# A change to a kernel

A Trainium2 kernel in Tile. Each change is traced through the code before it is run; then its result is given, and at the end why.

## The inputs

The reference program's inputs, by name, type and shape:

~~~text
x: float32 [2708, 256]
adj: float32 [2708, 2708]
L0_gnn_W: float32 [256, 256]
L0_gnn_B: float32 [256]
L0_ffn_Wg: float32 [256, 8]
L0_ffn_bg: float32 [8]
L0_ffn_W1: float32 [8, 256, 1024]
L0_ffn_b1: float32 [8, 1024]
L0_ffn_W2: float32 [8, 1024, 256]
L0_ffn_b2: float32 [8, 256]
L1_gnn_W: float32 [256, 256]
L1_gnn_b: float32 [256]
L1_ffn_W1: float32 [256, 1024]
L1_ffn_b1: float32 [1024]
L1_ffn_Wg: float32 [1024, 8]
L1_ffn_bg: float32 [8]
L1_ffn_Wd: float32 [8, 1024, 256]
L1_ffn_bd: float32 [8, 256]
L2_gnn_W: float32 [256, 256]
L2_gnn_attn_src: float32 [1, 256]
L2_gnn_attn_dst: float32 [1, 256]
L2_ffn_Wr: float32 [256, 8]
L2_ffn_br: float32 [8]
L2_ffn_W1: float32 [8, 256, 512]
L2_ffn_b1: float32 [8, 512]
L2_ffn_W2: float32 [8, 512, 256]
L2_ffn_b2: float32 [8, 256]
L2_ffn_gamma: float32 [256]
L2_ffn_beta: float32 [256]
L3_gnn_W: float32 [256, 256]
L3_gnn_a_l: float32 [4, 64]
L3_gnn_a_r: float32 [4, 64]
L3_ffn_weight: float32 [256, 256]
L3_ffn_bias: float32 [256]
~~~

## The kernel

This version passes the check below. Parts that the changes do not touch are left out, as marked.

~~~python
from contextlib import ExitStack
import concourse.bass as bass
import concourse.tile as tile
from concourse import mybir
from concourse.masks import make_identity
from concourse._compat import with_exitstack
F32 = mybir.dt.float32
U8 = mybir.dt.uint8
I32 = mybir.dt.int32
AF = mybir.ActivationFunctionType
ALU = mybir.AluOpType
AX = mybir.AxisListType
P = 128
N = 2708
D = 256
DC = D // P
E = 8
NT = (N + P - 1) // P
W = 512
GROUPS = [range(0, 9), range(9, 18), range(18, NT)]
GMAX = max(len(q) for q in GROUPS)
CHUNKS = [(c, min(W, N - c)) for c in range(0, N, W)]
EPS = 1e-5
BIG = 1e30
def rows(t):
    return min(P, N - t * P)
def tiles_of(c0, w):
    return [(t, t * P - c0, rows(t)) for t in range(c0 // P, (c0 + w + P - 1) // P)]
@with_exitstack
def adj_ffn4(ctx: ExitStack, tc: tile.TileContext, a: dict, out: bass.AP):
    nc = tc.nc
    v, s, g, te = nc.vector, nc.scalar, nc.gpsimd, nc.tensor
    const = ctx.enter_context(tc.tile_pool(name="const", bufs=1))
    work = ctx.enter_context(tc.tile_pool(name="work", bufs=3))
    small = ctx.enter_context(tc.tile_pool(name="small", bufs=3))
    pools = {}
    def psum_pool(stack, tmp, acc):
        pools["psum"] = stack.enter_context(
            tc.tile_pool(name="psum", bufs=1, space=bass.MemoryType.PSUM))
        pools["tmp"], pools["acc"] = tmp, acc
    def ps_tmp():
        return pools["psum"].tile([P, W], F32, tag="tmp", name="ps_tmp", bufs=pools["tmp"])
    def ps_acc():
        return pools["psum"].tile([P, W], F32, tag="acc", name="ps_acc", bufs=pools["acc"])
    ident = const.tile([P, P], F32, name="ident")
# ... lines 46 to 52 left out
    rev = const.tile([P, 1, E], F32, name="rev")
# ... lines 54 to 58 left out
    def row_bc(pool, name, n):
        ap = a[name]
        t = pool.tile([P, n], F32, name=name)
        g.dma_start(t, bass.AP(tensor=ap.tensor, offset=ap.offset, ap=[[0, P], [1, n]]))
        return t
    def mat(pool, name, n):
        t = pool.tile([P, DC, n], F32, name=name)
        g.dma_start(t, a[name].rearrange("(c p) n -> p c n", p=P))
        return t
    pinned = []
    def pin(last=None):
        pinned.append(tc.keep_in_program_order(
            s.preload_act_table_set("natural_log_exp_and_others")))
        if last is not None:
            tc.add_manual_dep(pinned[-1].ins, last, mybir.DependencyInfo(
                mybir.DependencyClass.NoSync, mybir.DependencyReason.DATA), reason="table")
    def lnexp(out, in_, func, **kw):
        i = s.activation(out, in_, func, **kw)
        tc.add_manual_dep(i.ins, pinned[-1].ins.name, mybir.DependencyInfo(
            mybir.DependencyClass.NoSync, mybir.DependencyReason.DATA), reason="table")
# ... lines 79 to 115 stand in the diff
        return mv, rsqrt(small, var, G)
    def norm_to(dst, t, i, st):
        v.tensor_scalar(dst, x[: rows(t), t, :], st[0][: rows(t), i, 0:1],
                        st[1][: rows(t), i : i + 1], op0=ALU.subtract, op1=ALU.mult)
    def turn_to(xT, xn, r):
        p = ps_tmp()
        for c in range(DC):
            te.transpose(p[:, c * P : c * P + r], xn[:, c * P : (c + 1) * P], ident[:r, :r])
        s.copy(xT, p[:, : DC * P].rearrange("p (c t) -> p c t", c=DC)[:, :, :r])
    def norm_project(pool, groups, w_sb, emit):
        for tiles in groups:
            st = stats(tiles)
            for i, t in enumerate(tiles):
                r = rows(t)
                xn = work.tile([P, D], F32, name="xn")[:r]
                norm_to(xn, t, i, st)
                xT = pool.tile([P, DC, P], F32, name="xT", bufs=3)
                turn_to(xT[:, :, :r], xn, r)
                p = ps_tmp()
                for c in range(DC):
                    te.matmul(p[:r, :D], lhsT=xT[:, c, :r], rhs=w_sb[:, c, :],
                              start=(c == 0), stop=(c == DC - 1))
                emit(t, r, p[:r, :D])
    def banks(tiles):
# ... lines 140 to 164 stand in the diff
        c = gt.tile([P, nt, E], F32, name="g_c", tag=f"g_c{nt}")
        v.tensor_tensor(c, vals, mx.to_broadcast([P, nt, E]), ALU.is_ge)
        v.tensor_tensor(c, c, rev.to_broadcast([P, nt, E]), ALU.mult)
        cm = gt.tile([P, nt, 1], F32, name="g_cm", tag=f"g_cm{nt}")
        v.tensor_reduce(cm, c, AX.X, ALU.max)
        oh = gt.tile([P, nt, E], F32, name="g_oh", tag=f"g_oh{nt}")
        v.tensor_tensor(oh, c, cm.to_broadcast([P, nt, E]), ALU.is_equal)
        return oh, mx
# ... lines 173 to 183 left out
    def top2_weights(gt, w, vals, nt):
        oh1, v1 = first_max(gt, vals, nt)
        rest = gt.tile([P, nt, E], F32, name="g_rest", tag=f"g_rest{nt}")
# ... lines 187 to 191 left out
        w1 = gt.tile([P, nt, 1], F32, name="g_w1", tag=f"g_w1{nt}")
        v.tensor_scalar(w1, e2, 1.0, None, op0=ALU.add)
# ... lines 194 to 197 left out
        o2 = gt.tile([P, nt, E], F32, name="g_o2", tag=f"g_o2{nt}")
        v.tensor_tensor(o2, oh2, e2.to_broadcast([P, nt, E]), ALU.mult)
        v.tensor_tensor(w, o1, o2, ALU.add)
        return (oh1, w1), (oh2, e2)
    def hidden(hT, xnT, w1, b1, c0, w, HC):
        for f in range(HC):
            p = ps_tmp()
            for c in range(DC):
# ... lines 206 to 258 stand in the diff
            v.tensor_copy(m, hot[0])
        else:
            v.tensor_tensor(m, hot[0], hot[1], ALU.add)
        if last_rows < P:
            v.tensor_tensor(m[:, G - 1, :], m[:, G - 1, :], tail_ok.to_broadcast([P, E]), ALU.mult)
        q = ps_tmp()
        flat = m.rearrange("p g e -> p (g e)")
        te.matmul(q[:, : G * E], lhsT=before, rhs=flat, start=True, stop=True)
# ... lines 267 to 270 left out
        base = pool.tile([P, G + 1, E], F32, name="r_base")
# ... lines 272 to 284 left out
        at = pool.tile([P, G, len(hot)], F32, name="r_at")
        for k, oh in enumerate(hot):
            v.tensor_tensor(m, oh, pos, ALU.mult)
            v.tensor_reduce(at[:, :, k : k + 1], m, AX.X, ALU.add)
        ix = pool.tile([P, G, len(hot)], I32, name="r_ix")
        v.tensor_copy(ix, at)
        return ix
    def blocks(pool, known, NB, B):
        M = B // P
# ... lines 294 to 304 left out
        hot = pool.tile([P, NB, E], F32, name="b_hot")
# ... lines 306 to 318 left out
        first = of(nb[:, :, 0], "b_first")
# ... lines 320 to 330 left out
        for i, (start, held) in enumerate(known[:-1]):
# ... lines 332 to 345 left out
        ix = pool.tile([P, NB, M], I32, name="b_ix")
# ... lines 347 to 366 left out
    B = 2 * P
    XW = D + 2
# ... lines 369 to 373 left out
            wT = pool.tile([E, P], F32, name="wT", bufs=3)
# ... lines 375 to 379 left out
        HC = 1024 // P
        ei, ix, used = blocks(pool, known, NB, B)
# ... lines 382 to 427 left out
                q = pools["psum"].tile([P, 2, D], F32, name="yacc", bufs=2)
# ... lines 429 to 439 left out
    g.iota(count, pattern=[[1, 64]], base=0, channel_multiplier=0,
           allow_small_or_imprecise_dtypes=True)
# ... lines 442 to 444 left out
    g.iota(lane, pattern=[[P, 2]], base=0, channel_multiplier=1,
           allow_small_or_imprecise_dtypes=True)
    tail_ok = const.tile([P, 1], F32, name="tail_ok")
    v.tensor_scalar(tail_ok, lane[:, 0:1], float(rows(NT - 1)), None, op0=ALU.is_lt)
    before = const.tile([P, P], F32, name="before")
    v.memset(before, 1.0)
    g.affine_select(before, before, pattern=[[1, P]], compare_op=ALU.is_gt, fill=0.0, base=0,
                    channel_multiplier=-1)
# ... lines 453 to 462 left out
    with tc.tile_pool(name="t0", bufs=1) as tp, tc.tile_pool(name="g0", bufs=3) as gp:
        w_sb = mat(tp, "L0_gnn_W", D)
        b_bc = row_bc(tp, "L0_gnn_B", D)
        wg = mat(tp, "L0_ffn_Wg", E)
        bg = row_bc(tp, "L0_ffn_bg", E)
        b2 = tp.tile([E, D], F32, name="b2")
        g.dma_start(b2, a["L0_ffn_b2"])
        choice = tp.tile([P, NT, 2], I32, name="choice")
        g.iota(choice, pattern=[[2 * P, NT], [1, 2]], base=0, channel_multiplier=2)
# ... lines 472 to 476 left out
        def send(tiles):
            G = len(tiles)
            t0 = tiles[0]
            st = stats(tiles)
            xr = gp.tile([P, G, 2, XW], F32, name="xr", tag=f"xr{G}", bufs=1)
            lg = gp.tile([P, G, E], F32, name="lg", bufs=1)
# ... lines 483 to 487 left out
                xT = gp.tile([P, DC, P], F32, name="xT", bufs=3)
# ... lines 489 to 494 left out
            wd = gp.tile([P, G, E], F32, name="wd", bufs=1)
# ... lines 496 to 505 left out
        with ExitStack() as sums:
# ... lines 507 to 509 left out
            for tiles in GROUPS:
                G = len(tiles)
                own = [(t, (t - tiles[0]) * P, rows(t)) for t in tiles]
                c0, w = tiles[0] * P, own[-1][1] + own[-1][2]
                pairs = banks(tiles)
                acc = [gsum.tile([P, 2, D], F32, name="acc2", bufs=(GMAX + 1) // 2) for _ in pairs]
                for j in range(NT):
# ... lines 517 to 522 left out
                    wt = gp.tile([P, GMAX * P], F32, name="wt", bufs=4)[:r, :w]
# ... lines 524 to 526 left out
                    for p, pair in zip(acc, pairs):
                        for n in pair:
                            _, k, q = own[n]
                            te.matmul(p[:q, n - pair[0], :], lhsT=wt[:, k : k + q],
                                      rhs=msg[:r, j, :], start=(j == 0 and n == pair[0]),
                                      stop=(j == NT - 1 and n == pair[-1]))
                for p, pair in zip(acc, pairs):
                    t, m, q = own[pair[0]][0], len(pair), own[pair[-1]][2]
                    v.tensor_tensor(x[:q, t : t + m, :], x[:q, t : t + m, :], p[:q, :m, :], ALU.add)
                send(tiles)
# ... lines 537 to 542 stand in the diff
        def weights0(e):
            wa = hp.tile([P, 2048 + 8], F32, name="wa", bufs=3)
            nc.sync.dma_start(wa, a["L0_ffn_W1b"][bass.ds(e, 1)].rearrange("e p n -> p (e n)"))
            wb = hp.tile([P, 2048], F32, name="wb", bufs=2)
            nc.sync.dma_start(wb, a["L0_ffn_W2p"][bass.ds(e, 1)].rearrange("e p n -> p (e n)"))
            return (wa[:, :2048].rearrange("p (c h) -> p c h", c=DC), wa[:, 2048:],
# ... lines 549 to 571 left out
        for t in range(NT):
            r = rows(t)
            d = ps_tmp()
            te.matmul(d[:r, :1], lhsT=cs[:, t * P : t * P + r], rhs=ones, start=True, stop=True)
            v.tensor_copy(deg[:r, t : t + 1], d[:r, :1])
        both = given[0].rearrange("(n k) d -> n (k d)", k=2)
        for t in range(NT):
            r = rows(t)
            o = hp.tile([P, 2 * D], F32, name="both", bufs=3)[:r]
            behind(nc.sync.dma_start(o, both[t * P : t * P + r, :]), "given0")
            v.tensor_tensor(x[:r, t, :], x[:r, t, :], o[:, :D], ALU.add)
# ... lines 583 to 610 stand in the diff
                G = len(tiles)
                t0 = tiles[0]
                st = stats(tiles)
                xr = gp.tile([P, G, XW], F32, name="xr", tag=f"xr{G}", bufs=1)
                lg = gp.tile([P, G, E], F32, name="lg", tag=f"lg{G}", bufs=1)
                v.memset(lg[:, G - 1, :], 0.0)
                for i0 in range(0, G, 4):
                    own = [(i, (i - i0) * P, rows(tiles[i])) for i in range(i0, min(i0 + 4, G))]
                    w = own[-1][1] + own[-1][2]
                    xT = gp.tile([P, DC, W], F32, name="xT4", bufs=2)
                    for i, k, r in own:
                        norm_to(xr[:r, i, :D], tiles[i], i, st)
                        turn_to(xT[:, :, k : k + r], xr[:r, i, :D], r)
                    hT = gp.tile([P, HC, W], F32, name="hT", bufs=1)
# ... lines 625 to 643 stand in the diff
                    r = rows(t)
                    scatter(taken[1], ix[:r, i, :], xr[:r, i, :], N - 1, "taken1")
                wd = gp.tile([P, G, E], F32, name="wd", bufs=1)
                v.tensor_tensor(wd, sel, probs, ALU.mult)
                one_each(gp, tiles, wd, bd)
            with ExitStack() as sums:
                psum_pool(sums, 4, 0)
                gsum = sums.enter_context(
                    tc.tile_pool(name="gsum", bufs=1, space=bass.MemoryType.PSUM))
                for tiles in GROUPS1:
                    own = [(t, (t - tiles[0]) * P, rows(t)) for t in tiles]
                    c0, w = tiles[0] * P, own[-1][1] + own[-1][2]
                    pairs = banks(tiles)
                    acc = [gsum.tile([P, 2, D], F32, name="acc2", bufs=4) for _ in pairs]
                    for j in range(NT):
# ... lines 659 to 661 left out
                        for t, k, q in own:
                            if t == j:
                                v.tensor_tensor(ad[:, k : k + r], ad[:, k : k + r], ident[:r, :r],
                                                ALU.add)
                        for p, pair in zip(acc, pairs):
                            for n in pair:
                                _, k, q = own[n]
                                te.matmul(p[:q, n - pair[0], :], lhsT=ad[:, k : k + q],
                                          rhs=sup[:r, j, :], start=(j == 0 and n == pair[0]),
# ... lines 671 to 680 stand in the diff
        with tc.tile_pool(name="h1", bufs=2) as hp, ExitStack() as sums:
            psum_pool(sums, 2, 3)
            def weights1(e):
                wb = hp.tile([P, 2048], F32, name="wb", bufs=3)
                nc.sync.dma_start(wb, a["L1_ffn_Wdp"][bass.ds(e, 1)].rearrange("e p n -> p (e n)"))
                return w1, b1, wb.rearrange("p (f d) -> p f d", d=D)
            expert_blocks(hp, 1, (N - E) // B + E, 14, known, taken[1], given[1], weights1)
            for t in range(NT):
                r = rows(t)
# ... lines 690 to 696 stand in the diff
        lnexp(e, e, AF.Exp)
        v.scalar_tensor_tensor(x[:q, t, :], o, 0.0, x[:q, t, :], op0=ALU.max, op1=ALU.add)
        v.scalar_tensor_tensor(x[:q, t, :], e, -1.0, x[:q, t, :], op0=ALU.add, op1=ALU.add)
    def score_columns(wa, n0, vec, nh, col):
        dk = D // nh
        for c in range(DC):
            o = work.tile([P, D], F32, name="o")
# ... lines 704 to 719 stand in the diff
        g.dma_start(b1, a["L2_ffn_b1"])
        b2 = tp.tile([E, D], F32, name="b2")
# ... lines 722 to 750 stand in the diff
                c0, w = t0 * P, own[-1][1] + own[-1][2]
                t0 += n
# ... lines 753 to 763 stand in the diff
                    v.tensor_tensor(rs[:q], p[:q, D : D + 1], rowe[:q, t, :], ALU.add)
                    v.reciprocal(rs[:q], rs[:q])
# ... lines 766 to 777 stand in the diff
                te.matmul(p[:, :E], lhsT=xb[:, c : c + 1].to_broadcast([P, P]), rhs=wr[:, c, :],
                          start=(c == 0), stop=(c == DC - 1))
            lg = hp.tile([P, 1, E], F32, name="lg", bufs=1)
            v.tensor_tensor(lg[:, 0, :], p[:, :E], br, ALU.add)
            rw = softmax8(hp, lg, 1)
            cap = float(-(-N * 5 // (4 * E)))
            sc = hp.tile([P, 1, E], F32, name="sc", bufs=1)
            v.tensor_scalar(sc, rw, float(N), 1e-30, op0=ALU.mult, op1=ALU.max)
            v.reciprocal(sc, sc)
            v.tensor_scalar(sc, sc, cap, 1.0, op0=ALU.mult, op1=ALU.min)
            v.tensor_tensor(rw, rw, sc, ALU.mult)
# ... lines 789 to 874 stand in the diff
    "L2_gnn_attn_src", "L2_gnn_attn_dst", "L2_ffn_Wr", "L2_ffn_br", "L2_ffn_W1", "L2_ffn_W2",
    "L2_ffn_b2", "L2_ffn_gamma", "L2_ffn_beta", "L3_gnn_a_l", "L3_gnn_a_r", "L3_ffn_bias",
]
def kernel(**inputs):
    import numpy as np
# ... lines 880 to 908 left out
~~~

## The check

Each version is built for the chip and then run in the instruction-level simulator with its race detector on. The run must end, and the outputs must be finite and agree with the reference within bounds. A version can fail by a data race, a semaphore race, a deadlock, NaN or inf, wrong values, a read of memory that it has not written, or a refusal by the build. The simulator fills memory that was never written with NaN and refuses most reads of bytes that still belong to an earlier tile. Tile gives a tile its slot at its first write; tiles of one tag take their slots in the order in which the code first writes them, while other ready work may be reordered; a deadlock over slots is found when the kernel is built.

## Change 1, to the kernel above

~~~diff
--- before.py
+++ after.py
@@ -79,37 +79,23 @@
     pin()
     def rsqrt(pool, val, n):
         y = pool.tile([P, n], F32, name="rs_y", tag=f"rs_y{n}", bufs=2)
-        lnexp(y, val, AF.Ln)
-        lnexp(y, y, AF.Exp, scale=-0.5)
         q = pool.tile([P, n], F32, name="rs_q", tag=f"rs_q{n}", bufs=2)
-        v.tensor_tensor(q, y, y, ALU.mult)
-        v.scalar_tensor_tensor(q, q, -0.5, val, op0=ALU.mult, op1=ALU.mult)
-        v.scalar_tensor_tensor(y, q, 1.5, y, op0=ALU.add, op1=ALU.mult)
+        v.tensor_scalar(q.bitcast(I32), val.bitcast(I32), 1, None, op0=ALU.logical_shift_right)
+        v.tensor_scalar(y.bitcast(I32), q.bitcast(I32), -1.0, float(0x5F3759DF), op0=ALU.mult,
+                        op1=ALU.add)
+        for _ in range(3):
+            v.tensor_tensor(q, y, y, ALU.mult)
+            v.scalar_tensor_tensor(q, q, -0.5, val, op0=ALU.mult, op1=ALU.mult)
+            v.scalar_tensor_tensor(y, q, 1.5, y, op0=ALU.add, op1=ALU.mult)
         return y
-    def ln_stats(src):
-        mv = small.tile([P, NT, 2], F32, name="mv", bufs=2)
-        v.memset(mv[:, NT - 1, :], 1.0)
-        for t in range(NT):
-            r = rows(t)
-            st = small.tile([P, 6], F32, name="st")
-            v.bn_stats(st[:r], src[:r, t, :])
-            v.bn_aggr(mv[:r, t, :], st[:r])
-        var = small.tile([P, NT], F32, name="var", bufs=2)
-        v.tensor_scalar(var, mv[:, :, 1], EPS, None, op0=ALU.add)
-        return mv, rsqrt(small, var, NT)
-    def norm(dst, src, t, st):
-        mv, rstd = st
-        r = rows(t)
-        v.tensor_scalar(dst, src[:r, t, :], mv[:r, t, 0:1], rstd[:r, t : t + 1],
-                        op0=ALU.subtract, op1=ALU.mult)
-    def stats(tiles):
+    def stats(tiles, src=None):
         G = len(tiles)
         mv = small.tile([P, G, 2], F32, name="mv", tag=f"mv{G}", bufs=2)
         v.memset(mv[:, G - 1, :], 1.0)
         for i, t in enumerate(tiles):
             r = rows(t)
             st = small.tile([P, 6], F32, name="st")
-            v.bn_stats(st[:r], x[:r, t, :])
+            v.bn_stats(st[:r], x[:r, t, :] if src is None else src[:r, i, :])
             v.bn_aggr(mv[:r, i, :], st[:r])
         var = small.tile([P, G], F32, name="var", tag=f"var{G}", bufs=2)
         v.tensor_scalar(var, mv[:, :, 1], EPS, None, op0=ALU.add)
@@ -140,25 +126,21 @@
         full = len(tiles) - (rows(tiles[-1]) < P)
         return ([range(n, min(n + 2, full)) for n in range(0, full, 2)]
                 + [range(n, n + 1) for n in range(full, len(tiles))])
-    def layernorm_T(xnT, keep=None):
-        st = ln_stats(x)
-        for t in range(NT):
-            r = rows(t)
-            xn = keep[:r, t, :] if keep is not None else work.tile([P, D], F32, name="xn")[:r]
-            norm(xn, x, t, st)
-            p = ps_tmp()
-            for c in range(DC):
-                te.transpose(p[:, c * P : c * P + r], xn[:, c * P : (c + 1) * P], ident[:r, :r])
-            s.copy(xnT[:, :, t * P : t * P + r],
-                   p[:, : DC * P].rearrange("p (c t) -> p c t", c=DC)[:, :, :r])
-    def project(xnT, w_sb, n, emit):
-        for t in range(NT):
-            r = rows(t)
-            p = ps_tmp()
-            for c in range(DC):
-                te.matmul(p[:r, :n], lhsT=xnT[:, c, t * P : t * P + r], rhs=w_sb[:, c, :n],
-                          start=(c == 0), stop=(c == DC - 1))
-            emit(t, r, p[:r, :n])
+    def norm_stretch(pool, c0, w):
+        own = tiles_of(c0, w)
+        st = stats([t for t, _, _ in own])
+        xT = pool.tile([P, DC, W], F32, name="xT4", bufs=2)
+        for i, (t, k, r) in enumerate(own):
+            xn = work.tile([P, D], F32, name="xn")[:r]
+            norm_to(xn, t, i, st)
+            turn_to(xT[:, :, k : k + r], xn, r)
+        return own, xT
+    def times(xT, k, r, w_sb, n):
+        p = ps_tmp()
+        for c in range(DC):
+            te.matmul(p[:r, :n], lhsT=xT[:, c, k : k + r], rhs=w_sb[:, c, :n],
+                      start=(c == 0), stop=(c == DC - 1))
+        return p[:r, :n]
     def first_max(gt, vals, nt):
         mx = gt.tile([P, nt, 1], F32, name="g_mx", tag=f"g_mx{nt}")
         v.tensor_reduce(mx, vals, AX.X, ALU.max)
@@ -206,53 +188,6 @@
                 te.matmul(p[:, :w], lhsT=w1[:, c, f * P : (f + 1) * P], rhs=xnT[:, c, c0 : c0 + w],
                           start=(c == 0), stop=(c == DC - 1))
             s.activation(hT[:, f, :w], p[:, :w], AF.Gelu, bias=b1(f))
-    def two_experts(hp, xnT, picked, wd, b1, b2, acc):
-        H = 512
-        HC = H // P
-        w1 = hp.tile([P, 2, DC, H], F32, name="w1", bufs=1)
-        w2 = hp.tile([P, 2, HC, D], F32, name="w2", bufs=1)
-        b1s = hp.tile([P, 2, HC], F32, name="b1s", bufs=1)
-        at = hp.tile([P, 2], F32, name="at", bufs=1)
-        ix = hp.tile([P, 2], I32, name="ix", bufs=1)
-        for k, (oh, _) in enumerate(picked):
-            o = hp.tile([P, E], F32, name="oe")
-            v.tensor_tensor(o, oh[:, 0, :], rev[:, 0, :], ALU.mult)
-            v.tensor_reduce(at[:, k : k + 1], o, AX.X, ALU.add)
-        v.tensor_scalar(ix, at, -1.0, float(E), op0=ALU.mult, op1=ALU.add)
-        for k in range(2):
-            e = nc.values_load(ix[0:1, k : k + 1], engines=[mybir.EngineType.SP], min_val=0,
-                               max_val=E - 1,
-                               skip_runtime_bounds_check_because="the index of a one of a one-hot")
-            nc.sync.dma_start(w1[:, k], a["L2_ffn_W1"][bass.ds(e, 1)].rearrange(
-                "e (c p) h -> p (e c) h", p=P))
-            nc.sync.dma_start(w2[:, k], a["L2_ffn_W2"][bass.ds(e, 1)].rearrange(
-                "e (c p) d -> p (e c) d", p=P))
-        for k, (oh, wt) in enumerate(picked):
-            o = hp.tile([P, HC, E], F32, name="ob")
-            v.tensor_tensor(o, b1.rearrange("p e f -> p f e"), oh.to_broadcast([P, HC, E]), ALU.mult)
-            v.tensor_reduce(b1s[:, k, :], o, AX.X, ALU.add)
-            v.tensor_scalar(w2[:, k], w2[:, k], wt[:, 0, :], None, op0=ALU.mult)
-        p = ps_tmp()
-        te.transpose(p[:E, :P], wd[:, 0, :], ident)
-        wT = hp.tile([E, P], F32, name="wT")
-        v.tensor_copy(wT, p[:E, :P])
-        p = ps_tmp()
-        te.matmul(p[:, :D], lhsT=wT, rhs=b2, start=True, stop=True)
-        bias = hp.tile([P, D], F32, name="b2w", bufs=1)
-        v.tensor_copy(bias, p[:, :D])
-        for t in range(NT):
-            v.tensor_tensor(acc[: rows(t), t, :], acc[: rows(t), t, :], bias[: rows(t)], ALU.add)
-        for c0, w in CHUNKS:
-            hT = hp.tile([P, 2 * HC, W], F32, name="hT")
-            for k in range(2):
-                hidden(hT[:, k * HC : (k + 1) * HC, :], xnT, w1[:, k], lambda f: b1s[:, k, f : f + 1],
-                       c0, w, HC)
-            for t, q0, r in tiles_of(c0, w):
-                p = ps_acc()
-                for f in range(2 * HC):
-                    te.matmul(p[:r, :D], lhsT=hT[:, f, q0 : q0 + r], rhs=w2[:, f // HC, f % HC, :],
-                              start=(f == 0), stop=(f == 2 * HC - 1))
-                v.tensor_tensor(acc[:r, t, :], acc[:r, t, :], p[:r, :D], ALU.add)
     def route(pool, hot, G, first_row, last_rows, known):
         m = pool.tile([P, G, E], F32, name="r_m")
         if len(hot) == 1:
@@ -537,6 +472,12 @@
     mp = ctx.enter_context(tc.tile_pool(name="mask", bufs=1))
     mask = mp.tile([P, NT, N], U8, name="mask")
     diag = mp.tile([P, NT, P], U8, name="diag")
+    HC = 1024 // P
+    Q = P // 4
+    early = ExitStack()
+    ep = early.enter_context(tc.tile_pool(name="early", bufs=1))
+    w_l1 = mat(ep, "L1_gnn_W", D)
+    b_l1 = row_bc(ep, "L1_gnn_b", D)
     with tc.tile_pool(name="h0", bufs=2) as hp, ExitStack() as sums:
         psum_pool(sums, 2, 3)
         cs = hp.tile([P, N], F32, name="cs", bufs=1)
@@ -583,28 +524,27 @@
             v.tensor_tensor(x[:r, t, :], x[:r, t, :], o[:, D:], ALU.add)
     GROUPS1 = [range(0, 8), range(8, 16), range(16, 20), range(20, NT)]
     known = [(None, none)]
-    HC = 1024 // P
     with tc.tile_pool(name="t1", bufs=1) as tp:
         w1 = mat(tp, "L1_ffn_W1", 1024)
         b1 = tp.tile([P, HC], F32, name="b1")
         g.dma_start(b1, a["L1_ffn_b1"])
         with tc.tile_pool(name="g1c", bufs=1) as g1c, tc.tile_pool(name="g1", bufs=2) as gp:
-            w_sb = mat(g1c, "L1_gnn_W", D)
-            b_bc = row_bc(g1c, "L1_gnn_b", D)
-            wg = gp.tile([P, HC, E], F32, name="wg", bufs=1)
-            g.dma_start(wg, a["L1_ffn_Wg"].rearrange("(c p) e -> p c e", p=P))
-            bg = gp.tile([E, 1], F32, name="bg", bufs=1)
-            g.dma_start(bg, a["L1_ffn_bg"].rearrange("(e o) -> e o", o=1))
-            bd = gp.tile([E, D], F32, name="bd", bufs=1)
+            wg = g1c.tile([P, HC, Q], F32, name="wg")
+            v.memset(wg, 0.0)
+            g.dma_start(wg[:, :, :E], a["L1_ffn_Wg"].rearrange("(c p) e -> p c e", p=P))
+            bg = row_bc(g1c, "L1_ffn_bg", E)
+            fold = g1c.tile([P, Q, 1], F32, name="fold")
+            v.tensor_reduce(fold, ident.rearrange("p (q z) -> p z q", z=Q), AX.X, ALU.add)
+            bd = g1c.tile([E, D], F32, name="bd")
             g.dma_start(bd, a["L1_ffn_bd"])
-            choice = gp.tile([P, NT, 1], I32, name="choice", bufs=1)
-            g.iota(choice, pattern=[[P, NT], [1, 1]], base=0, channel_multiplier=1)
+            choice1 = g1c.tile([P, NT, 1], I32, name="choice1")
+            g.iota(choice1, pattern=[[P, NT], [1, 1]], base=0, channel_multiplier=1)
             v.tensor_scalar(deg, deg, 1.0, None, op0=ALU.add)
             deg = rsqrt(tp, deg, NT)
             sup = gp.tile([P, NT, D], F32, name="sup", bufs=1)
             with ExitStack() as first:
                 psum_pool(first, 6, 0)
-                norm_project(gp, GROUPS, w_sb,
+                norm_project(gp, GROUPS, w_l1,
                              lambda t, r, p: v.tensor_scalar(sup[:r, t, :], p, deg[:r, t : t + 1],
                                                              None, op0=ALU.mult))
             def send1(tiles):
@@ -625,19 +565,20 @@
                     hidden(hT, xT, w1, lambda f: b1[:, f : f + 1], 0, w, HC)
                     p = ps_tmp()
                     for f in range(HC):
-                        te.matmul(p[:E, :w], lhsT=wg[:, f, :], rhs=hT[:, f, :w], start=(f == 0),
-                                  stop=(f == HC - 1))
-                    lT = gp.tile([E, W], F32, name="lT", bufs=1)
-                    s.activation(lT[:, :w], p[:E, :w], AF.Identity, bias=bg)
+                        q = f % 4 * Q
+                        te.matmul(p[q : q + Q, :w], lhsT=wg[:, f, :], rhs=hT[:, f, :w],
+                                  start=(f < 4), stop=(f >= HC - 4), tile_position=(0, q))
+                    lT = gp.tile([P, W], F32, name="lT", bufs=1)
+                    s.copy(lT[:, :w], p[:, :w])
                     p = ps_tmp()
                     for i, k, r in own:
-                        te.transpose(p[:r, (i - i0) * E : (i - i0 + 1) * E], lT[:, k : k + r],
-                                     ident[:E, :E])
-                        v.tensor_copy(lg[:r, i, :], p[:r, (i - i0) * E : (i - i0 + 1) * E])
+                        o = p[:r, (i - i0) * E : (i - i0 + 1) * E]
+                        te.matmul(o, lhsT=lT[:, k : k + r], rhs=fold[:, :E, 0], start=True, stop=True)
+                        v.tensor_tensor(lg[:r, i, :], o, bg[:r], ALU.add)
                 pin()
                 probs = softmax8(gp, lg, G)
                 sel, best = first_max(gp, probs, G)
-                v.tensor_copy(xr[:, :, D : D + 1].bitcast(I32), choice[:, t0 : t0 + G, :])
+                v.tensor_copy(xr[:, :, D : D + 1].bitcast(I32), choice1[:, t0 : t0 + G, :])
                 v.tensor_copy(xr[:, :, D + 1 : XW], best)
                 ix = route(gp, (sel,), G, t0 * P, rows(tiles[-1]), known)
                 for i, t in enumerate(tiles):
@@ -671,10 +612,10 @@
                                           stop=(j == NT - 1 and n == pair[-1]))
                     for p, pair in zip(acc, pairs):
                         t, m, q = own[pair[0]][0], len(pair), own[pair[-1]][2]
-                        o = work.tile([P, 2, D], F32, name="o2")[:q, :m, :]
+                        o = work.tile([P, 2, D], F32, name="o2", bufs=2)[:q, :m, :]
                         v.tensor_tensor(o, p[:q, :m, :],
                                         deg[:q, t : t + m, None].to_broadcast([q, m, D]), ALU.mult)
-                        v.tensor_tensor(o, o, b_bc[:q, None, :].to_broadcast([q, m, D]), ALU.add)
+                        v.tensor_tensor(o, o, b_l1[:q, None, :].to_broadcast([q, m, D]), ALU.add)
                         v.scalar_tensor_tensor(x[:q, t : t + m, :], o, 0.0, x[:q, t : t + m, :],
                                                op0=ALU.max, op1=ALU.add)
                     send1(tiles)
@@ -690,7 +631,7 @@
                 o = hp.tile([P, D], F32, name="mine", bufs=4)[:r]
                 behind(nc.sync.dma_start(o, given[1][t * P : t * P + r, :]), "given1")
                 v.tensor_tensor(x[:r, t, :], x[:r, t, :], o, ALU.add)
-    psum_pool(ctx, 3, 5)
+    early.close()
     def elu_add(o, t, q):
         e = work.tile([P, D], F32, name="elu_e")[:q]
         v.tensor_scalar(e, o, 0.0, None, op0=ALU.min)
@@ -704,16 +645,30 @@
             v.tensor_tensor(o, wa[:, c, :n0], vec, ALU.mult)
             v.tensor_reduce(wa[:, c, col : col + nh], o.rearrange("p (h d) -> p h d", h=nh),
                             AX.X, ALU.add)
-    def row_factor(Rb, xnT, wa, col, nh, c0, w):
-        for h in range(nh):
-            p = ps_tmp()
-            for c in range(DC):
-                te.matmul(p[:, :w], lhsT=wa[:, c, col + h : col + h + 1].to_broadcast([P, P]),
-                          rhs=xnT[:, c, c0 : c0 + w], start=(c == 0), stop=(c == DC - 1))
-            lnexp(Rb[:, h, :w], p[:, :w], AF.Exp, scale=0.8)
-    with tc.tile_pool(name="t2", bufs=1) as tp:
-        as_bc = row_bc(tp, "L2_gnn_attn_src", D)
-        ad_bc = row_bc(tp, "L2_gnn_attn_dst", D)
+    def row_scores(pool, kept, xT, wa, col, nh, c0, w):
+        p = ps_tmp()
+        for c in range(DC):
+            te.matmul(p[:nh, :w], lhsT=wa[:, c, col : col + nh], rhs=xT[:, c, :w],
+                      start=(c == 0), stop=(c == DC - 1))
+        er = pool.tile([nh, W], F32, name="er", bufs=1)
+        s.copy(er[:, :w], p[:nh, :w])
+        nc.sync.dma_start(kept[:, c0 : c0 + w], er[:, :w])
+    def row_factor(dst, kept, h, c0, w):
+        nc.sync.dma_start(dst, kept[h : h + 1, c0 : c0 + w].to_broadcast([P, w]))
+        lnexp(dst, dst, AF.Exp, scale=0.8)
+    NH, DK, WIDE = 4, D // 4, 2 * W
+    with tc.tile_pool(name="t3", bufs=1) as t3:
+        arena = t3.tile([P, DC * N], F32, name="arena")
+        al = row_bc(t3, "L3_gnn_a_l", D)
+        ar = row_bc(t3, "L3_gnn_a_r", D)
+        wf = mat(t3, "L3_ffn_weightT", D)
+        bf = row_bc(t3, "L3_ffn_bias", D)
+        ln8 = t3.tile([P, 1], F32, name="ln8")
+        v.memset(ln8, -18.420680743952367)
+        kept3 = tc.dram_tile([NH, N], F32, name="rows3")
+        sums = ExitStack()
+        psum_pool(sums, 3, 5)
+        tp = t3
         wr = mat(tp, "L2_ffn_Wr", E)
         br = row_bc(tp, "L2_ffn_br", E)
         b1 = tp.tile([P, E, 512 // P], F32, name="b1")
@@ -722,29 +677,31 @@
         g.dma_start(b2, a["L2_ffn_b2"])
         gam = row_bc(tp, "L2_ffn_gamma", D)
         bet = row_bc(tp, "L2_ffn_beta", D)
+        xnT = arena.rearrange("p (c n) -> p c n", c=DC)
+        xsum = tp.tile([P, DC, NT], F32, name="xsum")
+        mrs = tp.tile([P, NT, 2], F32, name="mrs")
         with tc.tile_pool(name="g2", bufs=1) as gp:
-            hh = gp.tile([P, NT, D + 2], F32, name="hh")
-            v.memset(hh[:, NT - 1, :], 0.0)
+            as_bc = row_bc(gp, "L2_gnn_attn_src", D)
+            ad_bc = row_bc(gp, "L2_gnn_attn_dst", D)
+            hh = gp.tile([P, NT, D + 1], F32, name="hh")
             G = gp.tile([P, NT, 1], F32, name="G")
             rowe = gp.tile([P, NT, 1], F32, name="rowe")
-            Rb = gp.tile([P, 1, N], F32, name="Rb")
+            Rb = gp.tile([P, N], F32, name="Rb")
             wa = gp.tile([P, DC, D + 2], F32, name="wa")
             g.dma_start(wa[:, :, :D], a["L2_gnn_WT"].rearrange("(c p) n -> p c n", p=P))
             score_columns(wa, D, as_bc, 1, D)
             score_columns(wa, D, ad_bc, 1, D + 1)
-            with tc.tile_pool(name="x2", bufs=1) as xp:
-                xnT = xp.tile([P, DC, N], F32, name="xnT")
-                layernorm_T(xnT)
-                for c0, w in CHUNKS:
-                    row_factor(Rb[:, :, c0 : c0 + w], xnT, wa, D + 1, 1, c0, w)
-                project(xnT, wa, D + 2, lambda t, r, p: s.copy(hh[:r, t, :], p))
-            lnexp(G, hh[:, :, D : D + 1], AF.Exp, scale=-0.8)
-            lnexp(rowe, hh[:, :, D + 1 : D + 2], AF.Exp, scale=-0.2)
-            v.tensor_scalar(rowe, rowe, 1e-8, None, op0=ALU.mult)
-            lnexp(hh[:, :, D : D + 1], hh[:, :, D : D + 1], AF.Exp)
-            for t in range(NT):
-                v.tensor_scalar(hh[:, t, :D], hh[:, t, :D], hh[:, t, D : D + 1], None,
-                                op0=ALU.mult)
+            kept = tc.dram_tile([1, N], F32, name="rows2")
+            for c0, w in CHUNKS:
+                own, xT = norm_stretch(gp, c0, w)
+                row_scores(gp, kept, xT, wa, D + 1, 1, c0, w)
+                row_factor(Rb[:, c0 : c0 + w], kept, 0, c0, w)
+                for t, k, r in own:
+                    p = times(xT, k, r, wa, D + 2)
+                    lnexp(hh[:r, t, D :], p[:, D : D + 1], AF.Exp)
+                    v.tensor_scalar(hh[:r, t, :D], p[:, :D], hh[:r, t, D :], None, op0=ALU.mult)
+                    lnexp(G[:r, t, :], p[:, D : D + 1], AF.Exp, scale=-0.8)
+                    lnexp(rowe[:r, t, :], p[:, D + 1 : D + 2], AF.Exp, scale=-0.2, bias=ln8[:r])
             t0 = 0
             for n in (5, 5, 4, 4, 4):
                 own = [(t, (t - t0) * P, rows(t)) for t in range(t0, t0 + n)]
@@ -753,11 +710,11 @@
                 acc = [ps_acc() for _ in own]
                 for j in range(NT):
                     r = rows(j)
-                    e = gp.tile([P, 5 * P], F32, name="e", bufs=3)
-                    v.scalar_tensor_tensor(e[:r, :w], Rb[:r, 0, c0 : c0 + w], G[:r, j, :],
+                    e = gp.tile([P, 5 * P], F32, name="e", bufs=4)
+                    v.scalar_tensor_tensor(e[:r, :w], Rb[:r, c0 : c0 + w], G[:r, j, :],
                                            mask[:r, j, c0 : c0 + w], op0=ALU.max, op1=ALU.mult)
                     for (t, k, q), p in zip(own, acc):
-                        te.matmul(p[:q, : D + 1], lhsT=e[:r, k : k + q], rhs=hh[:r, j, : D + 1],
+                        te.matmul(p[:q, : D + 1], lhsT=e[:r, k : k + q], rhs=hh[:r, j, :],
                                   start=(j == 0), stop=(j == NT - 1))
                 for (t, k, q), p in zip(own, acc):
                     rs = small.tile([P, 1], F32, name="rs")
@@ -766,12 +723,32 @@
                     o = work.tile([P, D], F32, name="o")[:q]
                     v.tensor_scalar(o, p[:q, :D], rs[:q], None, op0=ALU.mult)
                     elu_add(o, t, q)
+                tiles = [t for t, _, _ in own]
+                st = stats(tiles)
+                v.tensor_copy(mrs[:, tiles[0] : tiles[0] + len(tiles), 0], st[0][:, :, 0])
+                v.tensor_copy(mrs[:, tiles[0] : tiles[0] + len(tiles), 1], st[1])
+                for i, (t, k, q) in enumerate(own):
+                    xn = work.tile([P, D], F32, name="xn")[:q]
+                    norm_to(xn, t, i, st)
+                    p = ps_tmp()
+                    for c in range(DC):
+                        te.transpose(p[:, c * P : c * P + q], xn[:, c * P : (c + 1) * P],
+                                     ident[:q, :q])
+                        s.activation(xnT[:, c, t * P : t * P + q], p[:, c * P : c * P + q], AF.Copy,
+                                     accum_out=xsum[:, c, t : t + 1])
+        g3 = ExitStack()
+        gp = g3.enter_context(tc.tile_pool(name="g3", bufs=1))
+        wh = gp.tile([P, NT, NH, DK + 1], F32, name="wh")
+        G = gp.tile([P, NT, NH, 1], F32, name="G")
+        wa = gp.tile([P, DC, D + 2 * NH], F32, name="wa")
+        g.dma_start(wa[:, :, :D], a["L3_gnn_WT"].rearrange("(c p) n -> p c n", p=P))
+        score_columns(wa, D, ar, NH, D)
+        score_columns(wa, D, al, NH, D + NH)
+        H2 = 512
+        H2C = H2 // P
         with tc.tile_pool(name="h2", bufs=2) as hp:
-            xnT = hp.tile([P, DC, N], F32, name="xnT", bufs=1)
-            y = hp.tile([P, NT, D], F32, name="y", bufs=1)
-            layernorm_T(xnT, keep=y)
             xb = hp.tile([P, DC], F32, name="xb", bufs=1)
-            v.tensor_reduce(xb, xnT, AX.X, ALU.add)
+            v.tensor_reduce(xb, xsum, AX.X, ALU.add)
             v.tensor_scalar(xb, xb, 1.0 / N, None, op0=ALU.mult)
             p = ps_tmp()
             for c in range(DC):
@@ -789,86 +766,181 @@
             rw = softmax8(hp, rw, 1)
             wd = hp.tile([P, 1, E], F32, name="wd", bufs=1)
             picked = top2_weights(hp, wd, rw, 1)
-            two_experts(hp, xnT, picked, wd, b1, b2, y)
-            pin()
-            st = ln_stats(y)
+            w1 = hp.tile([P, 2, DC, H2], F32, name="w1", bufs=1)
+            w2 = hp.tile([P, 2, H2C, D], F32, name="w2", bufs=1)
+            b1s = hp.tile([P, 2, H2C], F32, name="b1s", bufs=1)
+            at = hp.tile([P, 2], F32, name="at", bufs=1)
+            ix = hp.tile([P, 2], I32, name="ix", bufs=1)
+            for k, (oh, _) in enumerate(picked):
+                o = hp.tile([P, E], F32, name="oe")
+                v.tensor_tensor(o, oh[:, 0, :], rev[:, 0, :], ALU.mult)
+                v.tensor_reduce(at[:, k : k + 1], o, AX.X, ALU.add)
+            v.tensor_scalar(ix, at, -1.0, float(E), op0=ALU.mult, op1=ALU.add)
+            chosen = [nc.values_load(ix[0:1, k : k + 1], engines=[mybir.EngineType.SP], min_val=0,
+                                     max_val=E - 1,
+                                     skip_runtime_bounds_check_because="the index of a one-hot's one")
+                      for k in range(2)]
+            for k, e in enumerate(chosen):
+                nc.sync.dma_start(w1[:, k], a["L2_ffn_W1"][bass.ds(e, 1)].rearrange(
+                    "e (c p) h -> p (e c) h", p=P))
+            for k, e in enumerate(chosen):
+                nc.sync.dma_start(w2[:, k], a["L2_ffn_W2"][bass.ds(e, 1)].rearrange(
+                    "e (c p) d -> p (e c) d", p=P))
+            for k, (oh, wt) in enumerate(picked):
+                o = hp.tile([P, H2C, E], F32, name="ob")
+                v.tensor_tensor(o, b1.rearrange("p e f -> p f e"), oh.to_broadcast([P, H2C, E]),
+                                ALU.mult)
+                v.tensor_reduce(b1s[:, k, :], o, AX.X, ALU.add)
+                v.tensor_scalar(w2[:, k], w2[:, k], wt[:, 0, :], None, op0=ALU.mult)
+            p = ps_tmp()
+            te.transpose(p[:E, :P], wd[:, 0, :], ident)
+            wT = hp.tile([E, P], F32, name="wT")
+            v.tensor_copy(wT, p[:E, :P])
+            p = ps_tmp()
+            te.matmul(p[:, :D], lhsT=wT, rhs=b2, start=True, stop=True)
+            bias = hp.tile([P, D], F32, name="b2w", bufs=1)
+            v.tensor_copy(bias, p[:, :D])
+            def experts(c0, w):
+                hT = []
+                for k in range(2):
+                    h = hp.tile([P, H2C, W], F32, name="hT", bufs=2)
+                    hidden(h, xnT, w1[:, k], lambda f: b1s[:, k, f : f + 1], c0, w, H2C)
+                    hT.append(h)
+                own = tiles_of(c0, w)
+                y = hp.tile([P, 4, D], F32, name="y", bufs=1)
+                for i, (t, q0, r) in enumerate(own):
+                    v.tensor_scalar(y[:r, i, :], x[:r, t, :], mrs[:r, t, 0:1], mrs[:r, t, 1:2],
+                                    op0=ALU.subtract, op1=ALU.mult)
+                    v.tensor_tensor(y[:r, i, :], y[:r, i, :], bias[:r], ALU.add)
+                    p = ps_acc()
+                    for k in range(2):
+                        for f in range(H2C):
+                            te.matmul(p[:r, :D], lhsT=hT[k][:, f, q0 : q0 + r], rhs=w2[:, k, f, :],
+                                      start=(k + f == 0), stop=(k == 1 and f == H2C - 1))
+                    v.tensor_tensor(y[:r, i, :], y[:r, i, :], p[:r, :D], ALU.add)
+                st = stats([t for t, _, _ in own], y)
+                for i, (t, q0, r) in enumerate(own):
+                    o = work.tile([P, D], F32, name="o")[:r]
+                    v.tensor_scalar(o, y[:r, i, :], st[0][:r, i, 0:1], st[1][:r, i : i + 1],
+                                    op0=ALU.subtract, op1=ALU.mult)
+                    v.tensor_tensor(o, o, gam[:r], ALU.mult)
+                    v.tensor_tensor(o, o, bet[:r], ALU.add)
+                    v.tensor_tensor(x[:r, t, :], x[:r, t, :], o, ALU.add)
+            def front(c0, w):
+                own, xT = norm_stretch(gp, c0, w)
+                row_scores(gp, kept3, xT, wa, D + NH, NH, c0, w)
+                for t, k, r in own:
+                    p = times(xT, k, r, wa, D + NH)
+                    s.copy(wh[:r, t, :, :DK], p[:, :D].rearrange("p (h d) -> p h d", h=NH))
+                    s.copy(wh[:r, t, :, DK], p[:, D : D + NH])
+            for n, (c0, w) in enumerate(CHUNKS):
+                experts(c0, w)
+                if n > 0:
+                    front(*CHUNKS[n - 1])
+            front(*CHUNKS[-1])
+        pin()
+        sums.close()
+        with tc.tile_pool(name="g3e", bufs=1) as ge, ExitStack() as sums:
+            psum_pool(sums, 2, 0)
+            slow = arena[:, : 4 * WIDE].rearrange("p (b k n) -> p b k n", b=2, k=2)
+            dT = arena[:, 4 * WIDE : 4 * WIDE + 2 * W].rearrange("p (b n) -> p b n", b=2)
+            stretches = [[(c, W) for c in (c0, c0 + W)] for c0 in range(0, N - WIDE, WIDE)]
+            rest = N - len(stretches) * WIDE
+            first = (rest // 2 + P - 1) // P * P
+            stretches.append([(N - rest, first), (N - rest + first, rest - first)])
+            turns = [(halves, pair) for halves in stretches for pair in range(2)]
+            def next_rows(m):
+                halves, pair = turns[m]
+                c0, w = halves[0][0], sum(q for _, q in halves)
+                for k in range(2):
+                    row_factor(slow[:, m % 2, k, :w], kept3, 2 * pair + k, c0, w)
+                return slow[:, m % 2]
+            ahead = next_rows(0)
             for t in range(NT):
-                q = rows(t)
+                r = rows(t)
+                lnexp(G[:r, t, :, 0], wh[:r, t, :, DK], AF.Exp, scale=-0.8)
+                lnexp(wh[:r, t, :, DK], wh[:r, t, :, DK], AF.Exp)
+                v.tensor_copy(mask[:r, t, t * P : t * P + r], diag[:r, t, :r])
+                v.tensor_tensor(wh[:r, t, :, :DK], wh[:r, t, :, :DK],
+                                wh[:r, t, :, DK : DK + 1].to_broadcast([r, NH, DK]), ALU.mult)
+            def close(oT, hf, i, t, k, q):
+                p = ps_tmp()
+                for pair in range(2):
+                    te.transpose(p[:q, pair * P : (pair + 1) * P], oT[:, pair, hf, k : k + q], ident)
+                te.transpose(p[:q, D : D + P], dT[:, hf, k : k + q], ident)
+                rs = small.tile([P, NH], F32, name="rs4")
+                v.reciprocal(rs[:q], p[:q, D : D + P].rearrange("p (h z) -> p h z", z=Q)[:, :, 0])
                 o = work.tile([P, D], F32, name="o")[:q]
-                norm(o, y, t, st)
-                v.tensor_tensor(o, o, gam[:q], ALU.mult)
-                v.tensor_tensor(o, o, bet[:q], ALU.add)
-                v.tensor_tensor(x[:q, t, :], x[:q, t, :], o, ALU.add)
-    NH, DK = 4, D // 4
-    with tc.tile_pool(name="t3", bufs=1) as tp:
-        al = row_bc(tp, "L3_gnn_a_l", D)
-        ar = row_bc(tp, "L3_gnn_a_r", D)
-        wf = mat(tp, "L3_ffn_weightT", D)
-        bf = row_bc(tp, "L3_ffn_bias", D)
-        xnT = tp.tile([P, DC, N], F32, name="xnT")
-        with tc.tile_pool(name="g3", bufs=1) as gp:
-            wh = gp.tile([P, NT, NH, DK + 1], F32, name="wh")
-            v.memset(wh[:, NT - 1], 0.0)
-            G = gp.tile([P, NT, NH, 1], F32, name="G")
-            wa = gp.tile([P, DC, D + 2 * NH], F32, name="wa")
-            g.dma_start(wa[:, :, :D], a["L3_gnn_WT"].rearrange("(c p) n -> p c n", p=P))
-            score_columns(wa, D, ar, NH, D)
-            score_columns(wa, D, al, NH, D + NH)
-            layernorm_T(xnT)
-            def take3(t, r, p):
-                s.copy(wh[:r, t, :, :DK], p[:, :D].rearrange("p (h d) -> p h d", h=NH))
-                s.copy(wh[:r, t, :, DK], p[:, D : D + NH])
-            project(xnT, wa, D + NH, take3)
-            lnexp(G, wh[:, :, :, DK : DK + 1], AF.Exp, scale=-0.8)
-            lnexp(wh[:, :, :, DK : DK + 1], wh[:, :, :, DK : DK + 1], AF.Exp)
-            for t in range(NT):
-                v.tensor_tensor(wh[:, t, :, :DK], wh[:, t, :, :DK],
-                                wh[:, t, :, DK : DK + 1].to_broadcast([P, NH, DK]), ALU.mult)
-            for j in range(NT):
-                r = rows(j)
-                v.tensor_copy(mask[:r, j, j * P : j * P + r], diag[:r, j, :r])
-            def next_rows(c0, w):
-                Rb = gp.tile([P, NH, W], F32, name="Rb", bufs=2)
-                row_factor(Rb, xnT, wa, D + NH, NH, c0, w)
-                return Rb
-            ahead = next_rows(*CHUNKS[0])
-            for n, (c0, w) in enumerate(CHUNKS):
-                own = tiles_of(c0, w)
+                for h in range(NH):
+                    s.activation(o[:, h * DK : (h + 1) * DK], p[:q, h * DK : (h + 1) * DK],
+                                 AF.Copy, scale=rs[:q, h : h + 1])
+                elu_add(o, t, q)
+            def last(tiles):
+                for g0 in range(0, len(tiles), 4):
+                    some = tiles[g0 : g0 + 4]
+                    c0 = some[0] * P
+                    own, xT = norm_stretch(gp, c0, some[-1] * P + rows(some[-1]) - c0)
+                    for t, k, r in own:
+                        p = times(xT, k, r, wf, D)
+                        o = work.tile([P, D], F32, name="o")
+                        v.tensor_tensor(o[:r], p, bf[:r], ALU.add)
+                        v.tensor_tensor(o[:r], o[:r], x[:r, t, :], ALU.add)
+                        nc.sync.dma_start(out[t * P : t * P + r, :], o[:r])
+            todo = []
+            for m, (halves, pair) in enumerate(turns):
+                c0, w = halves[0][0], sum(q for _, q in halves)
                 Rb = ahead
-                acc = [ps_acc() for _ in range(NH)]
+                if m + 1 < len(turns):
+                    ahead = next_rows(m + 1)
+                num = pools["psum"].tile([P, 2, W], F32, name="num", bufs=2)
+                den = pools["psum"].tile([P, W], F32, name="den", bufs=2)
+                held = []
                 for j in range(NT):
                     r = rows(j)
-                    if j == NT // 2 and n + 1 < len(CHUNKS):
-                        ahead = next_rows(*CHUNKS[n + 1])
-                    for h, p in enumerate(acc):
-                        e = gp.tile([P, W], F32, name="e", bufs=8)
-                        v.scalar_tensor_tensor(e[:r, :w], Rb[:r, h, :w],
-                                               G[:r, j, h, :], mask[:r, j, c0 : c0 + w],
-                                               op0=ALU.max, op1=ALU.mult)
-                        te.matmul(p[: DK + 1, :w], lhsT=wh[:r, j, h, :], rhs=e[:r, :w],
-                                  start=(j == 0), stop=(j == NT - 1))
-                oT = gp.tile([DK + 1, NH, W], F32, name="oT", bufs=1)
-                for h, p in enumerate(acc):
-                    s.copy(oT[:, h, :w], p[: DK + 1, :w])
-                for t, k, q in own:
-                    p = ps_tmp()
-                    for h in range(NH):
-                        te.transpose(p[:q, h * (DK + 1) : (h + 1) * (DK + 1)], oT[:, h, k : k + q],
-                                     ident[: DK + 1, : DK + 1])
-                    pv = p[:q, : NH * (DK + 1)].rearrange("p (h d) -> p h d", h=NH)
-                    rs = small.tile([P, NH, 1], F32, name="rs4")
-                    v.reciprocal(rs[:q], pv[:, :, DK : DK + 1])
-                    o = work.tile([P, D], F32, name="o")[:q]
-                    v.tensor_tensor(o.rearrange("p (h d) -> p h d", h=NH), pv[:, :, :DK],
-                                    rs[:q].to_broadcast([q, NH, DK]), ALU.mult)
-                    elu_add(o, t, q)
-        layernorm_T(xnT)
-        def last(t, r, p):
-            o = work.tile([P, D], F32, name="o")
-            v.tensor_tensor(o[:r], p, bf[:r], ALU.add)
-            v.tensor_tensor(o[:r], o[:r], x[:r, t, :], ALU.add)
-            nc.sync.dma_start(out[t * P : t * P + r, :], o[:r])
-        project(xnT, wf, D, last)
+                    es = []
+                    for k in range(2):
+                        e = ge.tile([P, WIDE], F32, name="e", bufs=7)
+                        v.scalar_tensor_tensor(e[:r, :w], Rb[:r, k, :w], G[:r, j, 2 * pair + k, :],
+                                               mask[:r, j, c0 : c0 + w], op0=ALU.max, op1=ALU.mult)
+                        es.append(e)
+                    for hf, (h0, q) in enumerate(halves):
+                        for k, e in enumerate(es):
+                            te.matmul(num[k * DK : (k + 1) * DK, hf, :q],
+                                      lhsT=wh[:r, j, 2 * pair + k, :DK],
+                                      rhs=e[:r, h0 - c0 : h0 - c0 + q],
+                                      start=(j == 0), stop=(j == NT - 1))
+                    held.append((j, r, es))
+                    if j % 2 == 0 and j < NT - 1:
+                        continue
+                    for i, ri, es in held:
+                        for hf, (h0, q) in enumerate(halves):
+                            for k, e in enumerate(es):
+                                z = Q * (2 * hf + k)
+                                te.matmul(den[z : z + Q, :q],
+                                          lhsT=wh[:ri, i, 2 * pair + k, DK : DK + 1].to_broadcast([ri, Q]),
+                                          rhs=e[:ri, h0 - c0 : h0 - c0 + q],
+                                          start=(i == 0), stop=(i == NT - 1), tile_position=(0, z))
+                    held = []
+                    if j > 2 and todo:
+                        todo.pop(0)()
+                if pair == 0:
+                    oT = ge.tile([P, 2, 2, W], F32, name="oT", bufs=1)
+                for hf, (h0, q) in enumerate(halves):
+                    s.copy(oT[:, pair, hf, :q], num[:, hf, :q])
+                    for k in range(2):
+                        z, y = Q * (2 * hf + k), Q * (2 * pair + k)
+                        s.copy(dT[y : y + Q, hf, :q], den[z : z + Q, :q])
+                if pair == 0:
+                    continue
+                tiles = []
+                for hf, (h0, q) in enumerate(halves):
+                    for i, (t, k, r) in enumerate(tiles_of(h0, q)):
+                        tiles.append(t)
+                        todo.append(lambda oT=oT, hf=hf, i=i, t=t, k=k, r=r: close(oT, hf, i, t, k, r))
+                    todo.append(lambda tiles=tiles[-len(tiles_of(h0, q)):]: last(tiles))
+            for f in todo:
+                f()
+        g3.close()
 _AS_THEY_ARE = [
     "x", "L0_gnn_W", "L0_gnn_B", "L0_ffn_Wg", "L0_ffn_bg", "L0_ffn_b2",
     "L1_gnn_W", "L1_gnn_b", "L1_ffn_W1", "L1_ffn_Wg", "L1_ffn_bg", "L1_ffn_bd",
~~~

### Trace

1. Hunks in order.
- `rsqrt` becomes an integer seed plus three Newton steps. `stats` gains `src`. `ln_stats`, `norm`, `layernorm_T`, `project` and `two_experts` go; `norm_stretch` and `times` come.
- Pool `early` holds `w_l1` and `b_l1`.
- L1 gate: `wg` widened to 32 columns, `fold`, column-tiled matmuls, `choice1`, `o2` at two slots.
- `row_scores`/`row_factor` go through DRAM tiles. Pool `t3` holds `arena`, `xsum`, `mrs`.
- The L2 front runs chunk by chunk. The L2 experts are interleaved with the L3 front.
- L3 attention: `num` (2 banks x 2), `den` (2), tmp (2), ring `e` of 7, deferred `todo`.

2. `rsqrt`. For val 1.0, bits 0x3F800000, the shift gives 0x1FC00000, and the next line computes 0x5F3759DF minus that. The Trainium skill states fp32 arithmetic in VectorE, exact below 2^24, so the seed loses about six low bits. That is a relative error near 1e-5, against the seed's own 3e-2. Three steps take 3e-2 to about 2e-3, 5e-6, then rounding. Shifts are exact on raw bits. In `stats`, column G-1 is preset by the `memset`, and only tile 21 is short (20 rows) and always comes last.

3. L1 gate. `q = f % 4 * Q` gives 0, 32, 64, 96, then again for f=4..7. `start=(f < 4)` opens each quadrant once. Could one start clear another group's bits? The skill's PSUM page puts the zero region at bank x written quadrants, and each output is exactly one quadrant, so no. `wg` is zeroed, then columns 0..7 are loaded. `s.copy(lT[:, :w], p[:, :w])` reads 128 written partitions. `fold[p, z]` is the sum over four blocks of ident, thus 1 where p mod 32 = z, so the second matmul adds the four partial logits. Output r x 8, then `bg[:r]`. The groups sharing that bank each finish in one matmul, so clearing bits harms none. `choice1` is filled by iota before `send1`.

4. Pool `early` opens after `mask`, stays open over h0 and t1, and closes after h1. Last read of `b_l1` is in GROUPS1, before the close. It adds 3072 bytes to h0, whose total cannot be formed because lines are left out.

5. L2 front. First chunk c0=0, w=512: tiles 0..3. `turn_to` fills xT for all 512 columns. `row_scores` writes `kept[:, 0:512]`, then `row_factor` reads the same range; the DRAM tile carries the dependency. Last chunk c0=2560, w=148: tiles 20, 21 with r=128, 20, and k=0, 128; all 148 columns are written. `hh[:r, t, D:]` is one column, written before its use as scalar. `rowe`: exp(-0.2s + ln 1e-8) equals the removed multiply by 1e-8, and `ln8` is set. Removal of `memset(hh[:, NT-1])`: every later read uses `[:r, j]`, r=20 for j=21.

6. L2 attention: groups 5,5,4,4,4 make 22. Banks: 3+5=8. After `elu_add`, `stats(tiles)` reads the new x; `mrs` takes mean and rstd. Transposes give 128 x q, and the activation writes `xnT` and one `xsum` column for each (c, t). For t=21, q=20, columns 2688..2707: full coverage of 2708. The mean is the sum over 22 columns, divided by N.

7. Experts and front. `experts(c0)` reads x with the saved `mrs`, adds `bias` and products, and only then changes x of its chunk. `front(CHUNKS[n-1])` reads chunk n-1, already final. hT: two tiles, two slots, in the order h0, h1; the readers of both are emitted before the next pair. `w1`, `w2`, `b1s` are filled before. y rows beyond r are never read, since `stats` uses `src[:r, i, :]`.

8. `sums.close()` closes a PSUM pool while the SBUF pool g3, opened later, stays open. Is a cross-space order refused? The spaces are separate memories, and within PSUM the close is last-in first-out. `g3e` closes before `g3.close()`. No printed line shows a refusal; some doubt remains.

9. L3 stretches: range(0, 1684, 1024) gives 0 and 1024; rest=660, first=384, second=276. Halves are tile-aligned (2048, 2432). `slow` uses arena floats 0..4095, `dT` 4096..5119, inside 5416. The xnT readers precede in the same tile, so they are ordered.

10. The PSUM count is tmp 2 + num 4 + den 2 = 8. `num[k * DK ...]` takes partitions 0..63 and 64..127, one bank for each hf. `den` uses z = 0, 32, 64, 96, one per (hf, k), each with `start=(i == 0)`. Separate quadrants again. All matmuls start at row 0, so no different row tiles meet in a bank. For the second `num`, no `tile_position` is given with output start 64; the skill says the column tile follows the output start, and 64 is a legal start.

11. Does ring `e` deadlock? j=0 takes two and holds them; j=1 takes two, then den reads all four. Middle j=10, 11 the same; j=20 holds, j=21 flushes. Four live at most, seven slots.

12. `oT` has one slot and `dT` is single, while `todo` is deferred. After a full stretch, todo has 4+1+4+1=10 entries. In the next pair-0 turn pops happen at j=3,5,...,21: ten. So every `close` is emitted before the pair-0 copies overwrite `dT` and a new `oT` is written. After the third stretch the list is drained by `for f in todo`. The default arguments bind oT and tiles.

13. `close`: oT transposes put head 2*pair+k at columns 64h. dT rows Q*(2*pair+k) are all written by both pairs, so the full 128-row transpose reads nothing unwritten. Columns D..D+127 end at 384 of 512. `[:, :, 0]` picks one denominator for each head. ScalarE reads PSUM with an SBUF scale, legal for that engine.

14. `slow[:, m % 2]`: turn m writes half (m+1)%2, last read in turn m-1, whose readers are already emitted. `kept3` is written by all fronts before `next_rows(0)`. Diagonal copy into `mask` comes before the first turn and after L2's reads.

15. Space in L3, bytes: x 22528, mask and diag 62392, t3 about 30460, g3 about 35600, g3e 28672+8192=36864, the printed tiles of work 13312. Sum about 201156, against about 212,800. Roughly 11.6 KB remain for const, small and what of work is not printed; the visible tiles of const and small take a few KB.

16. Weighing: no wrong index, open group, unwritten read or slot cycle was found. The residual risks are the pool close order, unseen space in h0, and the operand rules of the builder. The riskiest new access is the reuse of `oT`/`dT` under deferred closes; `if j > 2 and todo: todo.pop(0)()` empties exactly ten entries first. The forecast is a pass.

Verdict before the run: it passes the check (chance of passing: 80 in 100).

### Result

The version passed the check. It also gave the right result on a Trainium2 chip.

## Why change 1 passed

A near version was refused by the build:

~~~text
AssertionError: tensor_scalar on nc.gpsimd: op0=pow and op1=bypass must each be one of bypass, add, subtract, mult, max, min, is_equal, is_gt, is_ge, is_le, is_lt, the Pool engine's TENSOR_SCALAR op set (neuron-cc: NCC_IXCG966 "Instruction engine check failed (Pool)"; a bit-vector op pair is a Vector-engine-only form there, NCC_IBIR766). not_equal and the bit-vector ops run on nc.vector.tensor_scalar; divide, pow, mod and abs_max on neither engine's tensor_scalar
  line 407, in adj_ffn4: norm_project(gp, GROUPS, w_sb,
  line 110, in norm_project: st = stats(tiles)
  line 99, in stats: return mv, rsqrt(small, var, G)
  line 82, in rsqrt: g.tensor_scalar(y, val, -0.5, None, op0=ALU.pow)
~~~

From that version to this one:

~~~diff
--- before.py
+++ after.py
@@ -80,9 +80,12 @@
     def rsqrt(pool, val, n):
         y = pool.tile([P, n], F32, name="rs_y", tag=f"rs_y{n}", bufs=2)
-        g.tensor_scalar(y, val, -0.5, None, op0=ALU.pow)
         q = pool.tile([P, n], F32, name="rs_q", tag=f"rs_q{n}", bufs=2)
-        v.tensor_tensor(q, y, y, ALU.mult)
-        v.scalar_tensor_tensor(q, q, -0.5, val, op0=ALU.mult, op1=ALU.mult)
-        v.scalar_tensor_tensor(y, q, 1.5, y, op0=ALU.add, op1=ALU.mult)
+        v.tensor_scalar(q.bitcast(I32), val.bitcast(I32), 1, None, op0=ALU.logical_shift_right)
+        v.tensor_scalar(y.bitcast(I32), q.bitcast(I32), -1.0, float(0x5F3759DF), op0=ALU.mult,
+                        op1=ALU.add)
+        for _ in range(3):
+            v.tensor_tensor(q, y, y, ALU.mult)
+            v.scalar_tensor_tensor(q, q, -0.5, val, op0=ALU.mult, op1=ALU.mult)
+            v.scalar_tensor_tensor(y, q, 1.5, y, op0=ALU.add, op1=ALU.mult)
         return y
     def stats(tiles, src=None):
~~~

The weakest place is the new `rsqrt`, called from `stats` for every layer norm. The near version wrote `g.tensor_scalar(y, val, -0.5, None, op0=ALU.pow)`. The build refused it: `pow` is outside the Pool op set that the message lists, and the message adds that neither engine's tensor_scalar takes it. The deciding rule comes from the message.

The passing lines use only `logical_shift_right`, `mult` and `add`, all on `v`. The message sends the bit-vector ops to `nc.vector.tensor_scalar`. The shift stands alone, and the subtraction is a separate `mult`/`add`.

The values hold too. The Trainium skill's Vector page on scalar operands says raw-bit shifts are exact, while arithmetic on integers runs in fp32. The constant `0x5F3759DF` lies above 2^30, where fp32 steps are 128, and a result such as that for 1.0 lies between 2^29 and 2^30, where they are 64. That disturbs the seed by about 1e-5 relative. The seed's own error is about 3e-2, and `for _ in range(3)` reduces it to about 2e-3, then 5e-6, then rounding level. The near version had one such step behind `pow`. One step behind the integer seed would leave about 2e-3; whether the check would catch that is not run.

The trace in hindsight. Step 2 decided the numerical half: its six lost bits and its error sequence recount correctly. It did not test whether each op is legal for its engine, which is what the near version's message turns on. Step 15's terms add up to 201156, but they take only the `g3e` stage. The printed `w1`, `w2`, `hT`, `y` and `b2w` of `h2` already make 37888 bytes against 36864, so the larger stage was not added up. Step 8's doubt on the order of closing the pools, and step 4's unseen space in `h0`, rested on behaviour or lines not printed; the accepted build settles both. The chip run, with the right result, shows that the column-tiled groups of steps 3 and 10 gave right values there.

To carry over. When a rewrite changes the ops or the engine of a small arithmetic helper, check each op of a tensor_scalar against that engine's tensor_scalar set, then check what fp32 rounding of integer bit patterns does to the seed and whether the Newton steps remove it.
